# A change to a kernel

A Trainium2 kernel in raw Bass. Each change is traced through the code before it is run; then its result is given, and at the end why.

## The inputs

From the reference program:

~~~python
kernel_name = 'mk_vit_tower_d2_tok_img1024_r4_121459'
~~~

The reference program's inputs, by name, type and shape:

~~~text
x: float32 [16, 3, 96, 96]
L0_tok_W: float32 [256, 768]
L0_tok_b: float32 [256]
L0_tok_cls_token: float32 [1, 1, 256]
L0_tok_pos_enc: float32 [1, 37, 256]
L0_attn_w_up: float32 [1024, 256]
L0_attn_conv_w: float32 [512, 1, 4]
L0_attn_conv_b: float32 [512]
L0_attn_w_q: float32 [128, 4, 4]
L0_attn_w_k: float32 [128, 4, 4]
L0_attn_w_v: float32 [128, 4, 4]
L0_attn_w_ig: float32 [4, 1536]
L0_attn_b_ig: float32 [4]
L0_attn_w_fg: float32 [4, 1536]
L0_attn_b_fg: float32 [4]
L0_attn_ln_w: float32 [4, 128]
L0_attn_skip: float32 [512]
L0_attn_w_down: float32 [256, 512]
L0_ffn_router_w: float32 [256, 64]
L0_ffn_shared_gate_w: float32 [256, 128]
L0_ffn_shared_up_w: float32 [256, 128]
L0_ffn_shared_down_w: float32 [128, 256]
L0_ffn_expert_gate_k: float32 [64, 256, 128]
L0_ffn_expert_up_k: float32 [64, 256, 128]
L0_ffn_expert_down_k: float32 [64, 128, 256]
L1_attn_Wq: float32 [256, 256]
L1_attn_bq: float32 [256]
L1_attn_Wk: float32 [256, 256]
L1_attn_bk: float32 [256]
L1_attn_Wv: float32 [256, 256]
L1_attn_bv: float32 [256]
L1_attn_Wo: float32 [256, 256]
L1_ffn_w1: float32 [1024, 256]
L1_ffn_conv_w: float32 [1024, 1, 3]
L1_ffn_conv_b: float32 [1024]
L1_ffn_w2: float32 [256, 1024]
~~~

## The kernel

This version passes the check below. Parts that the changes do not touch are left out, as marked.

~~~python
from contextlib import ExitStack
import concourse.bass as bass
from concourse import mybir
F32 = mybir.dt.float32
F16 = mybir.dt.float16
BF16 = mybir.dt.bfloat16
ALU = mybir.AluOpType
ACT = mybir.ActivationFunctionType
AX = mybir.AxisListType.X
B, PATCHES, POS = 16, 36, 37
T = B * POS
HB = B // 2
HT = HB * POS
G, GT = B // 2, 2 * POS
D, DC = 256, 2
TOK_K = 6
INNER_C = 4
DH = 128
CONV = 4
E = 64
WE = 768
H1, HD1 = 16, 16
H1C = 8
SPILL = 64
PTW = 112
QH = 9
FC = 8
PARTS = ((0, 0), (0, 1), (1, 0))
MAGIC = 1.5 * 2.0 ** 23
NEG = -1.0e30
QK_SCALE = float(DH) ** -0.5
COLS = {}
# ... lines 33 to 38 left out
NCOLS = _n
def vit_tower(nc: bass.Bass, patches, tok_w, pos, cols, w_up, blocks, blocks_t, w_gates, w_down,
              w_router, w_shared, w_experts, l1_w, rope, ffn_w1, ffn_w2, out):
    with ExitStack() as ctx:
        def sb(name, shape, dt=F32):
            return ctx.enter_context(nc.sbuf_tensor(name, shape, dt))
        def sem(name):
            return ctx.enter_context(nc.semaphore(name))
        bank = [ctx.enter_context(nc.psum_tensor(f"bank{i}", [128, 512], F32)) for i in range(8)]
# ... lines 48 to 53 left out
        wdn = sb("wdn", [128, INNER_C, D])
# ... lines 55 to 61 left out
        ones = sb("ones", [128, 128])
# ... lines 63 to 67 left out
        restart_add = sb("restart_add", [INNER_C, B, POS])
        magic_col = sb("magic_col", [128, 1])
        eps_col = sb("eps_col", [128, 1])
        h = sb("h", [128, DC, T])
        xn = sb("xn", [128, DC, T])
        sq = sb("sq", [128, DC, T])
        rstd = sb("rstd", [128, T])
        root_warm = sb("root_warm", [128, 4])
        posb = sb("posb", [128, DC, POS])
        cls0 = sb("cls0", [128, DC])
        w1q = sb("w1q", [128, DC, 1024], BF16)
        w2q = sb("w2q", [128, FC, D], BF16)
        wabs = sb("wabs", [128, 2])
        wscale = sb("wscale", [128, 2])
        wmean = sb("wmean", [128, 2])
        arena = sb("arena", [128, 24064])
        where = [0]
        def take(n, start=None):
            if start is not None:
                where[0] = start
            a = where[0]
            where[0] += n
            assert where[0] <= 24064, where
            return arena[:, a:a + n]
        xm = take(INNER_C * T, 0).rearrange("p (c t) -> p c t", c=INNER_C)
        zs = take(INNER_C * T).rearrange("p (c t) -> p c t", c=INNER_C)
        xc = take(INNER_C * T).rearrange("p (c t) -> p c t", c=INNER_C)
        bd = take(12 * 128).rearrange("p (n m) -> p n m", n=12)
        bd_t = take(12 * 128).rearrange("p (n m) -> p n m", n=12)
        hst = take(INNER_C * T).rearrange("p (c t) -> p c t", c=INNER_C)
        q_hl = hst.rearrange("p c t -> p (c t)").bitcast(F16)
        k_hl = take(INNER_C * T + SPILL // 2).bitcast(F16)
        cacc = k_hl.bitcast(F32)[:, 0:INNER_C * T].rearrange("p (c t) -> p c t", c=INNER_C)
        v = take(G * 512).bitcast(F16).rearrange("p (w g m) -> p w g m", w=2, g=G)
        hraw = take(G * 512).rearrange("p (g m) -> p g m", g=G)
        lf = hraw.rearrange("p g m -> p (g m)")[0:INNER_C, 0:4 * T].rearrange("p (n t) -> p n t", n=4)
        patch_sb = arena[:, where[0] - G * 1024:where[0] - G * 1024 + TOK_K * B * PATCHES].rearrange(
            "p (k t) -> p k t", k=TOK_K)
        tokw = arena[:, where[0] - G * 1024 + TOK_K * B * PATCHES:
                     where[0] - G * 1024 + TOK_K * B * PATCHES + TOK_K * D].rearrange("p (k m) -> p k m", k=TOK_K)
        wraw1 = sb("wraw1", [128, DC, 1024])
        wraw2 = wup[:, :, :].rearrange("p a b -> p (a b)").rearrange("p (k m) -> p k m", k=FC)
# ... lines 110 to 143 left out
        gts = sb("gts", [64, T])
        arow = sb("arow", [INNER_C, T])
        rrow = sb("rrow", [INNER_C, 2, T])
        a3 = sb("a3", [96, T + SPILL], BF16)
        m3 = sb("m3", [96, T], BF16)
# ... lines 149 to 151 left out
        mrow = sb("mrow", [INNER_C, T])
        lcum = sb("lcum", [INNER_C, T])
# ... lines 154 to 160 left out
        stat = sb("stat", [GT, G * INNER_C, 6])
        mv = sb("mv", [GT, G * INNER_C, 2])
        tiny = sb("tiny", [GT, 6, G * INNER_C])
# ... lines 164 to 171 left out
        def col(name, i=0, rows=slice(0, 128)):
            a = COLS[name][0] + i
            return colp[rows, a:a + 1]
# ... lines 175 to 178 left out
        ld_bit = sem("ld_bit")
# ... lines 180 to 182 left out
        vec_step = sem("vec_step")
        act_step = sem("act_step")
        wscaled, wmean_done, wq_done = sem("wscaled"), sem("wmean_done"), sem("wq_done")
        wabs_done = sem("wabs_done")
        wmean_mm = sem("wmean_mm")
        bd_done = sem("bd_done")
        tok_mm = sem("tok_mm")
# ... lines 190 to 193 left out
        up_mm, xm_done, zs_done = sem("up_mm"), sem("xm_done"), sem("zs_done")
        conv_first, conv_done, xc_ready = sem("conv_first"), sem("conv_done"), sem("xc_ready")
        qk_mm, qkhi_done, qklo_done = sem("qk_mm"), sem("qkhi_done"), sem("qklo_done")
        gates_mm, gts_done = sem("gates_mm"), sem("gts_done")
        v_mm, v_done, vlo_done = sem("v_mm"), sem("v_done"), sem("vlo_done")
        absf_done, lnf_done, arow_done = sem("absf_done"), sem("lnf_done"), sem("arow_done")
        nrow_in, nrow_done, floor_mm = sem("nrow_in"), sem("nrow_done"), sem("floor_mm")
        s_mm, e_mm, d_done, c_done, c_split = sem("s_mm"), sem("e_mm"), sem("d_done"), sem("c_done"), sem("c_split")
        hv_mm, hraw_done, hstat_done = sem("hv_mm"), sem("hraw_done"), sem("hstat_done")
        hvar_done, hstd_done, hn_done = sem("hvar_done"), sem("hstd_done"), sem("hn_done")
        skip_done, ht_mm, hst_done, down0_mm = sem("skip_done"), sem("ht_mm"), sem("hst_done"), sem("down0_mm")
# ... lines 205 to 226 left out
        def half(x, c, hf):
            return x[:, c, hf * HT:(hf + 1) * HT]
        def images(ap):
            return ap.rearrange("p (b t) -> p b t", t=POS)
        LOOPS = E // 4 - 1
# ... lines 232 to 260 left out
        def _(pool):
            steps = [0]
            def link(ins):
                steps[0] += 1
                ins.then_inc(pool_step, 1)
                pool.wait_ge(pool_step, steps[0])
            def select(x, compare, fill, base, pattern, by, source=None):
                return pool.affine_select(out=x, in_=x if source is None else source, compare_op=compare, fill=fill,
                                          base=base, pattern=pattern, channel_multiplier=by)
# ... lines 270 to 295 left out
            link(pool.memset(restart_add[:, :, 0:1], NEG))
            pool.drain().then_inc(consts, 2)
            pool.wait_ge(ld_attn, 80)
            for dst, src in ((bd_t, blk_t), (bd, blk)):
                pool.tensor_tensor(dst.rearrange("p n (a b) -> p n a b", b=4),
                                   src[:, :, :].unsqueeze(2).broadcast_to([128, 12, 32, 4]),
                                   in_block[:, :].unsqueeze(1).unsqueeze(3).broadcast_to([128, 12, 32, 4]),
                                   ALU.mult).then_inc(bd_done, 1)
            for i, (raw, ints) in enumerate(((wraw1, w1q), (wraw2, w2q))):
                pool.wait_ge(wscaled, i + 1)
                link(pool.tensor_scalar(raw[:, :, :], raw[:, :, :], MAGIC, 1.0, ALU.subtract, ALU.min))
                pool.tensor_scalar(ints[:, :, :], raw[:, :, :], -1.0, None, ALU.max).then_inc(wq_done, 1)
            def split_low(w, slot, n):
                pool.wait_ge(whi_done, n + 1)
                pool.tensor_tensor(wlo[:, slot, :], w, whi[:, slot, :], ALU.subtract).then_inc(wlo_done, 1)
            split_low(shared_w[:, :], 3, 0)
            for e in range(3):
# ... lines 313 to 319 left out
        def _(pe):
            def layer_norm(n):
                for hf in range(2):
                    pe.wait_ge(h_ready, 4 * n + 2 * hf + 2)
                    for c in range(DC):
                        mm = pe.matmul(bank[4 + hf][:, 0:HT], mean_w[:, :], half(h, c, hf), start=c == 0, stop=c == DC - 1)
                    mm.then_inc(ln_mean, 1)
                for hf in range(2):
                    pe.wait_ge(ln_sq, 2 * n + hf + 1)
                    for c in range(DC):
                        mm = pe.matmul(bank[6 + hf][:, 0:HT], mean_w[:, :], half(sq, c, hf), start=c == 0, stop=c == DC - 1)
                    mm.then_inc(ln_var, 1)
# ... lines 332 to 344 left out
            for n in range(16):
# ... lines 346 to 348 left out
                if n >= 4:
                    pe.wait_ge((xm_done, zs_done)[n % 2], n // 2 - 1)
                for k in range(DC):
                    mm = pe.matmul(bank[n % 4][:, 0:HT], wup[:, k, m * 128:(m + 1) * 128], half(xn, k, hf),
# ... lines 353 to 363 left out
            pe.wait_ge(xm_done, 8)
            pe.wait_ge(zs_done, 8)
            for n in range(8):
                g = n
                b2 = 5 + n % 2
                if n >= 2:
                    pe.wait_ge(vlo_done, n - 1)
                for c in range(INNER_C):
                    mm = pe.matmul(bank[b2][0:GT, c * DH:(c + 1) * DH], xm[:, c, g * GT:(g + 1) * GT],
                                   bd[:, 8 + c, :], start=True, stop=True)
                mm.then_inc(v_mm, 1)
            for n in range(16):
                c, hf, kind = n // 4, (n // 2) % 2, n % 2
# ... lines 377 to 379 left out
                pe.matmul(bank[n % 4][:, 0:HT], bd[:, 4 * kind + c, :], half(xc, c, hf),
                          start=True, stop=True).then_inc(qk_mm, 1)
            pe.wait_ge(geff_done, 1)
            pe.wait_ge(vlo_done, 8)
            for hf in range(2):
                for c in range(INNER_C):
                    pe.matmul(bank[4 + hf][0:64, 0:HT], geff[:, c, :], half(xc, c, hf), start=c == 0, stop=False)
                for c in range(INNER_C):
                    mm = pe.matmul(bank[4 + hf][0:64, 0:HT], geff[:, 4 + c, :],
                                   half(xm, c, hf), start=False, stop=c == INNER_C - 1)
                mm.then_inc(gates_mm, 1)
            def scores(g):
                if g == 0:
                    pe.wait_ge(qklo_done, 16)
                if g >= 2:
                    pe.wait_ge(c_done, g - 1)
                tok = slice(g * GT, (g + 1) * GT)
                for c in range(INNER_C):
                    for i, (kw, qw) in enumerate(PARTS):
                        k_at = (kw * INNER_C + c) * T + g * GT
                        q_at = (qw * INNER_C + c) * T + g * GT
                        mm = pe.matmul(bank[g % 2][:, c * GT:(c + 1) * GT], k_hl[:, k_at:k_at + 128],
                                       q_hl[:, q_at:q_at + GT], start=i == 0, stop=i == 2)
                mm.then_inc(s_mm, 1)
                if g == 0:
                    pe.wait_ge(arow_done, 1)
                dst = bank[2 + g % 2]
                pe.matmul(dst[:, 0:INNER_C * GT], a3[0:68, g * GT:g * GT + 128], sel3[0:68, :, 0:GT], start=True, stop=False)
                for c in range(INNER_C):
                    pe.matmul(dst[:, c * GT:(c + 1) * GT], sel3[0:68, c, :], m3[0:68, tok], start=False, stop=False)
                pe.matmul(dst[:, 0:INNER_C * GT], ident_b[:, :], causal[:, :, :],
                          start=False, stop=True).then_inc(e_mm, 1)
            pe.wait_ge(consts, 2)
            scores(0)
            for g in range(G):
                if g + 1 < G:
                    scores(g + 1)
                if g == 0:
                    pe.wait_ge(nrow_done, 1)
                    for gg in range(G):
                        mm = pe.matmul(bank[7][0:GT, gg * INNER_C:(gg + 1) * INNER_C], nrow[:, gg * GT:(gg + 1) * GT],
                                       ident[0:INNER_C, 0:INNER_C], start=True, stop=True)
                    mm.then_inc(floor_mm, 1)
                    pe.wait_ge(gts_done, 2)
                pe.wait_ge(c_split, g + 1)
                if g >= 2:
                    pe.wait_ge(hstat_done, g - 1)
                    pe.wait_ge(hraw_done, g - 1)
                for c in range(INNER_C):
# ... lines 429 to 433 left out
                        mm = pe.matmul(bank[4 + g % 2][:, c * DH:(c + 1) * DH], (high, low)[cw],
                                       v[0:GT, vw, g, c * DH:(c + 1) * DH], start=i == 0, stop=i == 2)
                mm.then_inc(hv_mm, 1)
            pe.wait_ge(wabs_done, 2)
            pe.matmul(bank[3][:, 0:2], ones[:, :], wabs[:, :], start=True, stop=True).then_inc(wmean_mm, 1)
            for g in range(G):
                pe.wait_ge(hn_done, g + 1)
                if g >= 2:
                    pe.wait_ge(hst_done, g - 1)
                for c in range(INNER_C):
                    mm = pe.transpose(bank[g % 2][:, c * GT:(c + 1) * GT], hraw[0:GT, g, c * DH:(c + 1) * DH],
                                      ident[0:GT, 0:GT])
                mm.then_inc(ht_mm, 1)
            for hf in range(2):
                if hf == 0:
                    pe.wait_ge(hst_done, G)
                for m in range(DC):
                    for k in range(INNER_C):
                        mm = pe.matmul(bank[2 * hf + m][:, 0:HT], wdn[:, k, m * 128:(m + 1) * 128], half(hst, k, hf),
                                       start=k == 0, stop=k == INNER_C - 1)
                    mm.then_inc(down0_mm, 1)
            layer_norm(1)
            pe.wait_ge(ld_ffn, 32)
# ... lines 457 to 462 left out
            def into_hidden(dst, slot, at, hf, done):
                n = 0
                for k in range(DC):
                    w_at = slice(at + k * 128, at + (k + 1) * 128)
                    for w, x in ((whi, xhi), (whi, xlo), (wlo, xhi)):
                        mm = pe.matmul(dst[:, 0:HT], w[:, slot, w_at], half(x, k, hf), start=n == 0, stop=n == 5)
                        n += 1
                mm.then_inc(done, 1)
            def down(slot, hf, n, last=False):
                pe.wait_ge(alo_done, n + 1)
                s = hf
                for m in range(DC):
                    w_at = slice(512 + m * 128, 512 + (m + 1) * 128)
                    for i, (w, x) in enumerate(((whi, ahi), (whi, alo), (wlo, ahi))):
                        mm = pe.matmul(bank[2 * hf + m][:, 0:HT], w[:, slot, w_at], x[:, s, :],
                                       start=False, stop=last and i == 2, skip_group_check=True)
                mm.then_inc(down_mm, 1)
# ... lines 480 to 548 left out
            U = 3 * POS
# ... lines 550 to 565 left out
            def turn(b):
                pe.wait_ge(p_done, b // 2 + 1)
                if b >= 2:
                    pe.wait_ge(pt_done, b - 1)
                for u in range(6):
                    mm = pe.transpose(bank[2 + b % 2][0:2 * POS, 56 * u:56 * (u + 1)].bitcast(F16)[:, 0:U],
                                      ph[0:U, (b // 2) % 2, (b % 2) * 6 + u, :, :].rearrange("p w t -> p (w t)"),
                                      ident_h[0:U, 0:U])
                mm.then_inc(pt_mm, 1)
# ... lines 575 to 647 left out
        def _(a):
            def layer_norm(n):
                a.activation(root_warm[:, n:n + 1], eps_col[:, :], ACT.Sqrt)
                for hf in range(2):
                    a.wait_ge(ln_cent, 2 * n + hf + 1)
                    a.activation(sq[:, :, hf * HT:(hf + 1) * HT], xn[:, :, hf * HT:(hf + 1) * HT], ACT.Square).then_inc(ln_sq, 1)
                for hf in range(2):
                    a.wait_ge(ln_var, 2 * n + hf + 1)
                    a.activation(rstd[:, hf * HT:(hf + 1) * HT], bank[6 + hf][:, 0:HT], ACT.Sqrt,
                                 bias=eps_col[:, :]).then_inc(ln_std, 1)
            a.wait_ge(consts, 1)
            layer_norm(0)
            for n in range(8):
                a.wait_ge(up_mm, 2 * n + 2)
                hf, c = n // 4, n % 4
                a.activation(half(zs, c, hf), bank[(2 * n + 1) % 4][:, 0:HT], ACT.Silu).then_inc(zs_done, 1)
            for c in range(INNER_C):
                a.wait_ge(xm_done, 5 + c)
                a.activation(cacc[:, c, :], xm[:, c, :], ACT.Identity, bias=col("conv_b", c),
                             scale=col("conv_w", c * CONV + CONV - 1)).then_inc(conv_first, 1)
            for c in range(INNER_C):
                a.wait_ge(conv_done, c + 1)
                a.activation(xc[:, c, :], cacc[:, c, :], ACT.Silu).then_inc(xc_ready, 1)
            for g in range(G):
                a.wait_ge(v_mm, g + 1)
                if g == 0:
                    a.wait_ge(tok_mm, 4)
                a.activation(v[0:GT, 0, g, :], bank[5 + g % 2][0:GT, :], ACT.Copy).then_inc(v_done, 1)
            for n in range(16):
                c, hf, kind = n // 4, (n // 2) % 2, n % 2
                a.wait_ge(qk_mm, n + 1)
                at = c * T + hf * HT
                if kind:
                    a.activation(k_hl[:, at:at + HT], bank[n % 4][:, 0:HT], ACT.Copy).then_inc(qkhi_done, 1)
                else:
                    a.activation(q_hl[:, at:at + HT], bank[n % 4][:, 0:HT], ACT.Copy, scale=QK_SCALE).then_inc(qkhi_done, 1)
            a.wait_ge(absf_done, 1)
            a.activation(lf[:, 1, :], lf[:, 0, :], ACT.Exp, scale=-1.0).then_inc(act_step, 1)
            a.wait_ge(act_step, 1)
            a.activation(lf[:, 1, :], lf[:, 1, :], ACT.Ln, bias=ones[0:INNER_C, 0:1]).then_inc(lnf_done, 1)
            a.wait_ge(nrow_in, 1)
            a.activation(nrow[:, :], nrow[:, :], ACT.Exp, scale=-1.0).then_inc(nrow_done, 1)
            def decay(g):
                a.wait_ge(e_mm, g + 1)
                if g >= 2:
                    a.wait_ge(c_done, g - 1)
                a.activation(dmat[:, g % 2, :, :], bank[2 + g % 2][0:GT, 0:INNER_C * GT], ACT.Exp).then_inc(d_done, 1)
            decay(0)
            for g in range(G):
                if g + 1 < G:
                    decay(g + 1)
                a.wait_ge(hstat_done, g + 1)
                a.activation(hraw[0:GT, g, :], bank[4 + g % 2][0:GT, :], ACT.Copy).then_inc(hraw_done, 1)
            for c in range(INNER_C):
                a.activation(xc[:, c, :], xc[:, c, :], ACT.Copy, scale=col("skip", c)).then_inc(skip_done, 1)
            a.wait_ge(ld_bit, 64)
            for i, (raw, free) in enumerate(((wraw1, k_hl), (wraw2, q_hl))):
                a.activation(free[:, 0:2048], raw[:, :, :].rearrange("p a b -> p (a b)"), ACT.Abs,
                             accum_out=wabs[:, i:i + 1]).then_inc(wabs_done, 1)
            a.wait_ge(hvar_done, 1)
            a.activation(tiny[:, 3, :], tiny[:, 2, :], ACT.Sqrt, bias=eps_col[0:GT, :]).then_inc(hstd_done, 1)
            a.wait_ge(wmean_done, 1)
            for i, raw in enumerate((wraw1, wraw2)):
                a.activation(raw[:, :, :], raw[:, :, :], ACT.Identity, bias=magic_col[:, :],
                             scale=wscale[:, i:i + 1]).then_inc(wscaled, 1)
            layer_norm(1)
            a.wait_ge(ld_ffn, 32)
            a.activation(whi[:, 3, :], shared_w[:, :], ACT.Copy).then_inc(whi_done, 1)
            for hf in range(2):
                a.wait_ge(xn_ready, 2 + hf + 1)
                a.activation(xhi[:, :, hf * HT:(hf + 1) * HT], xn[:, :, hf * HT:(hf + 1) * HT], ACT.Copy).then_inc(xhi_done, 1)
            a.wait_ge(route_mm, 1)
            a.activation(aff[:, :, :].rearrange("p g e -> p (g e)"), bank[7][0:GT, :], ACT.Sigmoid).then_inc(aff_done, 1)
            def split_high(slot, reads):
                a.activation(whi[:, slot, :], stage[:, slot, :], ACT.Copy).then_inc(whi_done, 1)
            for e in range(3):
                if e % 2 == 0:
                    a.wait_ge(ld_stage[e // 2], 16)
                split_high(e, e)
            def silu(b, s, n):
                a.wait_ge(gate_mm, n + 1)
                a.activation(sg[:, s, :], b[:, 0:HT], ACT.Silu).then_inc(silu_done, 1)
# ... lines 730 to 766 left out
            U = 3 * POS
            def exps(n):
                a.wait_ge(sc_sub, n + 1)
                a.activation(pr[0:U, n % 2, :, :], pr[0:U, n % 2, :, :], ACT.Exp, scale=1.0 / 16.0).then_inc(sc_exp, 1)
            def outputs(b):
                a.wait_ge(pv_mm, b + 1)
                a.activation(otok[0:POS, b, :], bank[4 + b % 2][0:POS, 0:D], ACT.Copy).then_inc(ot_done, 1)
# ... lines 774 to 802 left out
        def _(d):
            steps = [0]
            def link(ins):
                steps[0] += 1
                ins.then_inc(vec_step, 1)
                d.wait_ge(vec_step, steps[0])
            def magnitude(out, x):
                return d.scalar_tensor_tensor(out=out, in0=x, scalar=-1.0, in1=x, op0=ALU.mult, op1=ALU.max)
            def layer_norm(n):
                for hf in range(2):
                    tok = slice(hf * HT, (hf + 1) * HT)
                    d.wait_ge(h_ready, 4 * n + 2 * hf + 2)
                    d.wait_ge(ln_mean, 2 * n + hf + 1)
                    d.tensor_tensor(xn[:, :, tok], h[:, :, tok],
                                    bank[4 + hf][:, 0:HT].unsqueeze(1).broadcast_to([128, DC, HT]), ALU.subtract).then_inc(ln_cent, 1)
                for hf in range(2):
                    tok = slice(hf * HT, (hf + 1) * HT)
                    d.wait_ge(ln_std, 2 * n + hf + 1)
                    link(d.reciprocal(rstd[:, tok], rstd[:, tok]))
                    d.tensor_tensor(xn[:, :, tok], xn[:, :, tok],
                                    rstd[:, tok].unsqueeze(1).broadcast_to([128, DC, HT]), ALU.mult).then_inc(xn_ready, 1)
            def add_to_h(banks, done, first):
                for hf in range(2):
                    for m in range(DC):
                        d.wait_ge(done, first + 2 * hf + m + 1)
                        d.tensor_tensor(half(h, m, hf), half(h, m, hf), banks[2 * hf + m][:, 0:HT], ALU.add).then_inc(h_ready, 1)
# ... lines 829 to 841 left out
            for n in range(8):
                hf, c = n // 4, n % 4
                d.wait_ge(up_mm, 2 * n + 1)
                d.tensor_copy(half(xm, c, hf), bank[(2 * n) % 4][:, 0:HT]).then_inc(xm_done, 1)
            d.wait_ge(geff_mm, 1)
            d.tensor_copy(geff[:, :, :].rearrange("p a b -> p (a b)"), bank[4][:, :]).then_inc(geff_done, 1)
# ... lines 848 to 854 left out
                    if back < CONV - 1:
                        link(ins)
                ins.then_inc(conv_done, 1)
            for n in range(G):
                d.wait_ge(v_done, n + 1)
                d.tensor_tensor(v[0:GT, 1, n, :], bank[5 + n % 2][0:GT, :], v[0:GT, 0, n, :], ALU.subtract).then_inc(vlo_done, 1)
            for n in range(16):
                c, hf, kind = n // 4, (n // 2) % 2, n % 2
                d.wait_ge(qkhi_done, n + 1)
                hi, lo = c * T + hf * HT, (INNER_C + c) * T + hf * HT
                if kind:
                    d.tensor_tensor(k_hl[:, lo:lo + HT], bank[n % 4][:, 0:HT], k_hl[:, hi:hi + HT], ALU.subtract).then_inc(qklo_done, 1)
                else:
                    d.scalar_tensor_tensor(out=q_hl[:, lo:lo + HT], in0=bank[n % 4][:, 0:HT], scalar=QK_SCALE,
                                           in1=q_hl[:, hi:hi + HT], op0=ALU.mult, op1=ALU.subtract).then_inc(qklo_done, 1)
            d.memset(k_hl[:, 2 * INNER_C * T:2 * INNER_C * T + SPILL], 0.0)
            for hf in range(2):
                d.wait_ge(gates_mm, hf + 1)
                d.tensor_scalar(gts[:, hf * HT:(hf + 1) * HT], bank[4 + hf][0:64, 0:HT], col("gate_b", 0, slice(0, 64)),
                                None, ALU.add).then_inc(gts_done, 1)
            d.wait_ge(gts_done, 2)
            d.tensor_scalar(lf[:, 2, :], gts[32:32 + INNER_C, :], 0.0, None, ALU.min)
            magnitude(lf[:, 0, :], gts[32:32 + INNER_C, :]).then_inc(absf_done, 1)
            d.wait_ge(lnf_done, 1)
            link(d.tensor_tensor(lf[:, 3, :], lf[:, 2, :], lf[:, 1, :], ALU.subtract))
            d.wait_ge(consts, 2)
            link(d.tensor_tensor_scan(lcum[:, :], restart_mul[:, :, :].rearrange("p b t -> p (b t)"), lf[:, 3, :], 0.0,
                                      ALU.mult, ALU.add))
            link(d.tensor_tensor(arow[:, :], gts[0:INNER_C, :], lcum[:, :], ALU.subtract))
            link(d.tensor_tensor_scan(mrow[:, :], restart_add[:, :, :].rearrange("p b t -> p (b t)"), arow[:, :], NEG,
                                      ALU.add, ALU.max))
            d.tensor_tensor(nrow[:, :], mrow[:, :], lcum[:, :], ALU.add).then_inc(nrow_in, 1)
            link(d.tensor_scalar(mrow[:, :], mrow[:, :], -1.0, None, ALU.mult))
            rows = ((arow, a3), (mrow, m3))
            for x, parts in rows:
                ins = d.tensor_copy(parts[0:INNER_C, 0:T], x[:, :])
            link(ins)
            for i, (x, parts) in enumerate(rows):
                ins = d.tensor_tensor(rrow[:, i, :], x[:, :], parts[0:INNER_C, 0:T], ALU.subtract)
            link(ins)
            for i, (x, parts) in enumerate(rows):
                ins = d.tensor_copy(parts[32:32 + INNER_C, 0:T], rrow[:, i, :])
            link(ins)
            for i, (x, parts) in enumerate(rows):
                link(d.tensor_copy(x[:, :], parts[32:32 + INNER_C, 0:T]))
                ins = d.tensor_tensor(parts[64:64 + INNER_C, 0:T], rrow[:, i, :], x[:, :], ALU.subtract)
            ins.then_inc(arow_done, 1)
            def weights(g):
                d.wait_ge(d_done, g + 1)
                d.wait_ge(s_mm, g + 1)
                d.tensor_tensor(cmat[:, g % 2, :], bank[g % 2][0:GT, 0:INNER_C * GT],
                                dmat[:, g % 2, :, :].rearrange("p c s -> p (c s)"), ALU.mult).then_inc(c_done, 1)
                d.wait_ge(c_done, g + 1)
                if g >= 2:
                    d.wait_ge(hv_mm, g - 1)
                high, low = (c_hl[:, g % 2, w, 0:INNER_C * GT] for w in range(2))
                link(d.tensor_copy(high, cmat[:, g % 2, :]))
                d.tensor_tensor(low, cmat[:, g % 2, :], high, ALU.subtract).then_inc(c_split, 1)
            weights(0)
            for g in range(G):
                if g + 1 < G:
                    weights(g + 1)
                d.wait_ge(hv_mm, g + 1)
                for c in range(INNER_C):
                    ins = d.bn_stats(stat[:, g * INNER_C + c, :], bank[4 + g % 2][0:GT, c * DH:(c + 1) * DH])
                ins.then_inc(hstat_done, 1)
            d.wait_ge(hstat_done, G)
            for n in range(G * INNER_C):
                ins = d.bn_aggr(mv[:, n, :], stat[:, n, :])
            d.wait_ge(floor_mm, 1)
            d.tensor_copy(floor_t[:, :], bank[7][0:GT, 0:G * INNER_C])
            link(d.tensor_copy(csum[:, :], bank[6][0:GT, 0:G * INNER_C]))
# ... lines 927 to 930 left out
            link(d.tensor_tensor(tiny[:, 1, :], tiny[:, 0, :], tiny[:, 0, :], ALU.mult))
            d.tensor_tensor(tiny[:, 2, :], tiny[:, 1, :], mv[:, :, 1], ALU.mult).then_inc(hvar_done, 1)
            d.wait_ge(hstd_done, 1)
            link(d.reciprocal(tiny[:, 4, :], tiny[:, 3, :]))
            link(d.tensor_tensor(tiny[:, 5, :], tiny[:, 4, :], tiny[:, 0, :], ALU.mult))
            d.wait_ge(hraw_done, G)
            for g in range(G):
                for c in range(INNER_C):
                    n = g * INNER_C + c
                    ins = d.tensor_scalar(hraw[0:GT, g, c * DH:(c + 1) * DH], hraw[0:GT, g, c * DH:(c + 1) * DH],
                                          mv[:, n, 0:1], tiny[:, 5, n:n + 1], ALU.subtract, ALU.mult)
                ins.then_inc(hn_done, 1)
            d.wait_ge(wmean_mm, 1)
            link(d.tensor_scalar(wmean[:, :], bank[3][:, 0:2], 1.0 / (D * 1024), 1e-5, ALU.mult, ALU.max))
            d.reciprocal(wscale[:, :], wmean[:, :]).then_inc(wmean_done, 1)
            d.wait_ge(skip_done, INNER_C)
            for g in range(G):
                d.wait_ge(ht_mm, g + 1)
                tok = slice(g * GT, (g + 1) * GT)
                for c in range(INNER_C):
                    ins = d.scalar_tensor_tensor(out=hst[:, c, tok], in0=bank[g % 2][:, c * GT:(c + 1) * GT],
                                                 scalar=col("ln_w", c), in1=xc[:, c, tok], op0=ALU.mult, op1=ALU.add)
                link(ins)
                d.tensor_tensor(hst[:, :, tok], hst[:, :, tok], zs[:, :, tok], ALU.mult).then_inc(hst_done, 1)
            add_to_h(bank[0:4], down0_mm, 0)
            layer_norm(1)
            for hf in range(2):
                tok = slice(hf * HT, (hf + 1) * HT)
                d.wait_ge(xhi_done, hf + 1)
                d.tensor_tensor(xlo[:, :, tok], xn[:, :, tok], xhi[:, :, tok], ALU.subtract).then_inc(xlo_done, 1)
            d.wait_ge(aff_done, 1)
            for g in range(G):
# ... lines 963 to 993 left out
            def four_experts(it):
                for j in range(4):
                    for hf in range(2):
                        r = 3 * (2 * j + hf)
                        hidden(bank[4 + (r + 1) % 4], bank[4 + (r + 2) % 4], hf, it * 8 + (2 * j + hf + 2))
# ... lines 999 to 1006 left out
            def low_part(n):
                hf, qk, m = n // 4, n // 2 % 2, n % 2
                hl = (q1_hl, k1_hl)[qk]
                d.wait_ge(rope_hi, n + 1)
                d.tensor_tensor(half(hl[:, 1], m, hf), rsum[:, n % 2, :], half(hl[:, 0], m, hf), ALU.subtract).then_inc(rope_done, 1)
# ... lines 1012 to 1041 left out
            U = 3 * POS
            def scores_of(n):
                return bank[n % 2][0:U, 0:12 * POS].rearrange("p (n t) -> p n t", t=POS)
            def subtract_max(n):
                d.wait_ge(sc_mm, n + 1)
                link(d.tensor_reduce(smx[0:U, n % 2, 0, :], scores_of(n), AX, ALU.max))
                d.tensor_tensor(pr[0:U, n % 2, :, :], scores_of(n),
                                smx[0:U, n % 2, 0, :].unsqueeze(2).broadcast_to([U, 12, POS]), ALU.subtract).then_inc(sc_sub, 1)
            def v1_low(n):
                d.wait_ge(v1hi_done, n + 1)
                d.tensor_tensor(v1[0:POS, 1, 2 * n:2 * n + 2, :], bank[4 + n % 2][0:POS, :].rearrange("p (b m) -> p b m", b=2),
                                v1[0:POS, 0, 2 * n:2 * n + 2, :], ALU.subtract).then_inc(v1lo_done, 1)
# ... lines 1054 to 1072 left out
            def token_scales(n):
                for i in range(2):
                    if i == 0:
                        d.wait_ge(amaxt_mm, n + 1)
                    ins = d.tensor_reduce(tmx[:, 4 * i:4 * i + 4], bank[4 + i][0:GT, :].rearrange("p (g f) -> p g f", g=4), AX, ALU.max)
                link(ins)
                link(d.tensor_scalar(tmx[:, :], tmx[:, :], 1e-5, None, ALU.max))
                link(d.reciprocal(tsc[:, 0, :], tmx[:, :]))
                d.tensor_scalar(tsc[:, 1, :], tmx[:, :], 1.0 / 127.0, None, ALU.mult)
                d.tensor_scalar(tsc[:, 0, :], tsc[:, 0, :], 127.0, None, ALU.mult).then_inc(tsc_done, 1)
                d.wait_ge(tsct_mm, n + 1)
                d.tensor_copy(tscT[:, :], bank[6][0:2 * G, 0:GT]).then_inc(tsct_done, 1)
            def inverse_scales(n):
                d.wait_ge(bc_mm, 2 * n + 2)
                for i in range(2):
                    ins = d.tensor_scalar(binv[:, i * HT:(i + 1) * HT], bank[6 + i][:, 0:HT], wmean[:, n:n + 1], None, ALU.mult)
                ins.then_inc(bc_done, 1)
            def quantize(dst, src, hf, done, by):
                n = src.shape[1]
                link(d.tensor_tensor(src, src, bank[4 + hf][:, 0:HT].unsqueeze(1).broadcast_to([128, n, HT]), ALU.mult))
                link(d.tensor_scalar(src, src, 127.0, -128.0, ALU.min, ALU.max))
                d.tensor_scalar(dst, src, MAGIC, MAGIC, ALU.add, ALU.subtract).then_inc(done, by)
# ... lines 1095 to 1142 left out
def _kmajor(w):
    k, m = w.shape
    return w.reshape(k // 128, 128, m).transpose(1, 0, 2)
def _columns(v):
    return v.reshape(-1, 128).T
def _rope_tables():
    import numpy as np
    freqs = np.float32(10000.0) ** (-np.arange(0, HD1, 2).astype(np.float32) / np.float32(HD1))
    ang = np.arange(POS, dtype=np.float32)[None, :] * freqs[:, None].astype(np.float32)
    f = (np.arange(128) % HD1) // 2
    sign = np.where(np.arange(128) % 2 == 0, -1.0, 1.0).astype(np.float32)[:, None]
    return np.stack([np.cos(ang)[f], np.sin(ang)[f] * sign], axis=1).astype(np.float32)
# ... lines 1155 to 1172 left out
    def expert(gate, up, down):
        n = gate.shape[0]
        rows = [w.reshape(n, 2, 128, 128).transpose(0, 2, 1, 3).reshape(n, 128, 256) for w in (gate, up)]
        return np.concatenate([*rows, down], axis=2)
# ... lines 1177 to 1187 left out
def kernel(**inputs):
    import numpy as np
    import concourse.bacc as bacc
    from concourse.bass_utils import run_bass_kernel_spmd
    nc = bacc.Bacc("TRN2", target_bir_lowering=False, num_devices=1)
    arrays = {k: np.ascontiguousarray(v) for k, v in _layouts({k: np.asarray(v) for k, v in inputs.items()}).items()}
    args = {k: nc.dram_tensor(k, v.shape, mybir.dt.from_np(v.dtype), kind="ExternalInput").ap() for k, v in arrays.items()}
    out = nc.dram_tensor("out", (128, DC, T), F32, kind="ExternalOutput").ap()
    vit_tower(nc, out=out, **args)
    r = run_bass_kernel_spmd(nc, [arrays], core_ids=[0])
    return r.results[0]["out"].transpose(2, 1, 0).reshape(B, POS, D)
~~~

## The check

Each version is built for the chip and then run in the instruction-level simulator with its race detector on. The run must end, and the outputs must be finite and agree with the reference within bounds. A version can fail by a data race, a semaphore race, a deadlock, NaN or inf, wrong values, a read of memory that it has not written, or a refusal by the build. The simulator fills memory that was never written with NaN and refuses most reads of bytes that still belong to an earlier tile.

## Change 1, to the kernel above

~~~diff
--- before.py
+++ after.py
@@ -72,7 +72,7 @@
         xn = sb("xn", [128, DC, T])
         sq = sb("sq", [128, DC, T])
         rstd = sb("rstd", [128, T])
-        root_warm = sb("root_warm", [128, 4])
+        root_warm = sb("root_warm", [128, 5])
         posb = sb("posb", [128, DC, POS])
         cls0 = sb("cls0", [128, DC])
         w1q = sb("w1q", [128, DC, 1024], BF16)
@@ -101,6 +101,7 @@
         v = take(G * 512).bitcast(F16).rearrange("p (w g m) -> p w g m", w=2, g=G)
         hraw = take(G * 512).rearrange("p (g m) -> p g m", g=G)
         lf = hraw.rearrange("p g m -> p (g m)")[0:INNER_C, 0:4 * T].rearrange("p (n t) -> p n t", n=4)
+        mid = lf[:, 0, :].bitcast(BF16).rearrange("p (n t) -> p n t", n=2)
         patch_sb = arena[:, where[0] - G * 1024:where[0] - G * 1024 + TOK_K * B * PATCHES].rearrange(
             "p (k t) -> p k t", k=TOK_K)
         tokw = arena[:, where[0] - G * 1024 + TOK_K * B * PATCHES:
@@ -197,6 +198,9 @@
         gates_mm, gts_done = sem("gates_mm"), sem("gts_done")
         v_mm, v_done, vlo_done = sem("v_mm"), sem("v_done"), sem("vlo_done")
         absf_done, lnf_done, arow_done = sem("absf_done"), sem("lnf_done"), sem("arow_done")
+        hcoef_done, hnv_done = sem("hcoef_done"), sem("hnv_done")
+        arow_in, mrow_in, gate_hi, gate_rest, gate_mid, mid_placed = (
+            sem("arow_in"), sem("mrow_in"), sem("gate_hi"), sem("gate_rest"), sem("gate_mid"), sem("mid_placed"))
         nrow_in, nrow_done, floor_mm = sem("nrow_in"), sem("nrow_done"), sem("floor_mm")
         s_mm, e_mm, d_done, c_done, c_split = sem("s_mm"), sem("e_mm"), sem("d_done"), sem("c_done"), sem("c_split")
         hv_mm, hraw_done, hstat_done = sem("hv_mm"), sem("hraw_done"), sem("hstat_done")
@@ -301,6 +305,13 @@
                                    src[:, :, :].unsqueeze(2).broadcast_to([128, 12, 32, 4]),
                                    in_block[:, :].unsqueeze(1).unsqueeze(3).broadcast_to([128, 12, 32, 4]),
                                    ALU.mult).then_inc(bd_done, 1)
+            pool.wait_ge(zs_done, 8)
+            pool.wait_ge(qk_mm, 16)
+            pool.wait_ge(gates_mm, 2)
+            for c in range(INNER_C):
+                link(pool.tensor_scalar(xc[:, c, :], xc[:, c, :], col("skip", c), None, ALU.mult))
+                link(pool.tensor_tensor(xc[:, c, :], xc[:, c, :], zs[:, c, :], ALU.mult))
+                pool.tensor_scalar(zs[:, c, :], zs[:, c, :], col("ln_w", c), None, ALU.mult).then_inc(skip_done, 1)
             for i, (raw, ints) in enumerate(((wraw1, w1q), (wraw2, w2q))):
                 pool.wait_ge(wscaled, i + 1)
                 link(pool.tensor_scalar(raw[:, :, :], raw[:, :, :], MAGIC, 1.0, ALU.subtract, ALU.min))
@@ -365,9 +376,9 @@
             pe.wait_ge(zs_done, 8)
             for n in range(8):
                 g = n
-                b2 = 5 + n % 2
-                if n >= 2:
-                    pe.wait_ge(vlo_done, n - 1)
+                b2 = 5 + n % 3
+                if n >= 3:
+                    pe.wait_ge(vlo_done, n - 2)
                 for c in range(INNER_C):
                     mm = pe.matmul(bank[b2][0:GT, c * DH:(c + 1) * DH], xm[:, c, g * GT:(g + 1) * GT],
                                    bd[:, 8 + c, :], start=True, stop=True)
@@ -402,7 +413,10 @@
                                        q_hl[:, q_at:q_at + GT], start=i == 0, stop=i == 2)
                 mm.then_inc(s_mm, 1)
                 if g == 0:
-                    pe.wait_ge(arow_done, 1)
+                    pe.wait_ge(wabs_done, 2)
+                    pe.matmul(bank[7][:, 64:66], ones[:, :], wabs[:, :], start=True, stop=True).then_inc(wmean_mm, 1)
+                    pe.wait_ge(arow_done, 2)
+                    pe.wait_ge(mid_placed, 2)
                 dst = bank[2 + g % 2]
                 pe.matmul(dst[:, 0:INNER_C * GT], a3[0:68, g * GT:g * GT + 128], sel3[0:68, :, 0:GT], start=True, stop=False)
                 for c in range(INNER_C):
@@ -434,10 +448,9 @@
                         mm = pe.matmul(bank[4 + g % 2][:, c * DH:(c + 1) * DH], (high, low)[cw],
                                        v[0:GT, vw, g, c * DH:(c + 1) * DH], start=i == 0, stop=i == 2)
                 mm.then_inc(hv_mm, 1)
-            pe.wait_ge(wabs_done, 2)
-            pe.matmul(bank[3][:, 0:2], ones[:, :], wabs[:, :], start=True, stop=True).then_inc(wmean_mm, 1)
             for g in range(G):
                 pe.wait_ge(hn_done, g + 1)
+                pe.wait_ge(hnv_done, g + 1)
                 if g >= 2:
                     pe.wait_ge(hst_done, g - 1)
                 for c in range(INNER_C):
@@ -445,8 +458,7 @@
                                       ident[0:GT, 0:GT])
                 mm.then_inc(ht_mm, 1)
             for hf in range(2):
-                if hf == 0:
-                    pe.wait_ge(hst_done, G)
+                pe.wait_ge(hst_done, G // 2 * (hf + 1))
                 for m in range(DC):
                     for k in range(INNER_C):
                         mm = pe.matmul(bank[2 * hf + m][:, 0:HT], wdn[:, k, m * 128:(m + 1) * 128], half(hst, k, hf),
@@ -665,14 +677,13 @@
                 a.wait_ge(xm_done, 5 + c)
                 a.activation(cacc[:, c, :], xm[:, c, :], ACT.Identity, bias=col("conv_b", c),
                              scale=col("conv_w", c * CONV + CONV - 1)).then_inc(conv_first, 1)
+            a.wait_ge(tok_mm, 4)
             for c in range(INNER_C):
+                for g in (2 * c, 2 * c + 1):
+                    a.wait_ge(v_mm, g + 1)
+                    a.activation(v[0:GT, 0, g, :], bank[5 + g % 3][0:GT, :], ACT.Copy).then_inc(v_done, 1)
                 a.wait_ge(conv_done, c + 1)
                 a.activation(xc[:, c, :], cacc[:, c, :], ACT.Silu).then_inc(xc_ready, 1)
-            for g in range(G):
-                a.wait_ge(v_mm, g + 1)
-                if g == 0:
-                    a.wait_ge(tok_mm, 4)
-                a.activation(v[0:GT, 0, g, :], bank[5 + g % 2][0:GT, :], ACT.Copy).then_inc(v_done, 1)
             for n in range(16):
                 c, hf, kind = n // 4, (n // 2) % 2, n % 2
                 a.wait_ge(qk_mm, n + 1)
@@ -685,6 +696,22 @@
             a.activation(lf[:, 1, :], lf[:, 0, :], ACT.Exp, scale=-1.0).then_inc(act_step, 1)
             a.wait_ge(act_step, 1)
             a.activation(lf[:, 1, :], lf[:, 1, :], ACT.Ln, bias=ones[0:INNER_C, 0:1]).then_inc(lnf_done, 1)
+            a.wait_ge(ld_bit, 64)
+            for i, (raw, free) in enumerate(((wraw1, sq), (wraw2, xn))):
+                a.activation(free[:, :, :].rearrange("p c t -> p (c t)").bitcast(F16)[:, 0:2048],
+                             raw[:, :, :].rearrange("p a b -> p (a b)"), ACT.Abs,
+                             accum_out=wabs[:, i:i + 1]).then_inc(wabs_done, 1)
+                if i == 0:
+                    a.wait_ge(arow_in, 1)
+                    a.activation(a3[0:INNER_C, 0:T], arow[:, :], ACT.Copy).then_inc(gate_hi, 1)
+            a.wait_ge(mrow_in, 1)
+            a.activation(m3[0:INNER_C, 0:T], mrow[:, :], ACT.Copy, scale=-1.0).then_inc(gate_hi, 1)
+            for i, parts in enumerate((a3, m3)):
+                a.wait_ge(gate_rest, i + 1)
+                a.activation(mid[:, i, :], rrow[:, i, :], ACT.Copy).then_inc(gate_mid, 1)
+            for i, parts in enumerate((a3, m3)):
+                a.wait_ge(gate_mid, i + 1)
+                a.activation(parts[32:32 + INNER_C, 0:T], mid[:, i, :], ACT.Copy).then_inc(mid_placed, 1)
             a.wait_ge(nrow_in, 1)
             a.activation(nrow[:, :], nrow[:, :], ACT.Exp, scale=-1.0).then_inc(nrow_done, 1)
             def decay(g):
@@ -698,18 +725,22 @@
                     decay(g + 1)
                 a.wait_ge(hstat_done, g + 1)
                 a.activation(hraw[0:GT, g, :], bank[4 + g % 2][0:GT, :], ACT.Copy).then_inc(hraw_done, 1)
-            for c in range(INNER_C):
-                a.activation(xc[:, c, :], xc[:, c, :], ACT.Copy, scale=col("skip", c)).then_inc(skip_done, 1)
-            a.wait_ge(ld_bit, 64)
-            for i, (raw, free) in enumerate(((wraw1, k_hl), (wraw2, q_hl))):
-                a.activation(free[:, 0:2048], raw[:, :, :].rearrange("p a b -> p (a b)"), ACT.Abs,
-                             accum_out=wabs[:, i:i + 1]).then_inc(wabs_done, 1)
+                if g in (1, 3):
+                    if g == 1:
+                        a.wait_ge(wmean_done, 1)
+                    i, raw = ((0, wraw1), (1, wraw2))[g // 2]
+                    a.activation(raw[:, :, :], raw[:, :, :], ACT.Identity, bias=magic_col[:, :],
+                                 scale=wscale[:, i:i + 1]).then_inc(wscaled, 1)
+            a.activation(root_warm[:, 4:5], eps_col[:, :], ACT.Sqrt)
             a.wait_ge(hvar_done, 1)
             a.activation(tiny[:, 3, :], tiny[:, 2, :], ACT.Sqrt, bias=eps_col[0:GT, :]).then_inc(hstd_done, 1)
-            a.wait_ge(wmean_done, 1)
-            for i, raw in enumerate((wraw1, wraw2)):
-                a.activation(raw[:, :, :], raw[:, :, :], ACT.Identity, bias=magic_col[:, :],
-                             scale=wscale[:, i:i + 1]).then_inc(wscaled, 1)
+            a.wait_ge(hcoef_done, 1)
+            for g in range(G):
+                for c in range(INNER_C - 1):
+                    n = g * INNER_C + c
+                    head = hraw[0:GT, g, c * DH:(c + 1) * DH]
+                    ins = a.activation(head, head, ACT.Identity, bias=tiny[:, 1, n:n + 1], scale=tiny[:, 5, n:n + 1])
+                ins.then_inc(hn_done, 1)
             layer_norm(1)
             a.wait_ge(ld_ffn, 32)
             a.activation(whi[:, 3, :], shared_w[:, :], ACT.Copy).then_inc(whi_done, 1)
@@ -855,9 +886,9 @@
                     if back < CONV - 1:
                         link(ins)
                 ins.then_inc(conv_done, 1)
-            for n in range(G):
-                d.wait_ge(v_done, n + 1)
-                d.tensor_tensor(v[0:GT, 1, n, :], bank[5 + n % 2][0:GT, :], v[0:GT, 0, n, :], ALU.subtract).then_inc(vlo_done, 1)
+                for n in (2 * c, 2 * c + 1):
+                    d.wait_ge(v_done, n + 1)
+                    d.tensor_tensor(v[0:GT, 1, n, :], bank[5 + n % 3][0:GT, :], v[0:GT, 0, n, :], ALU.subtract).then_inc(vlo_done, 1)
             for n in range(16):
                 c, hf, kind = n // 4, (n // 2) % 2, n % 2
                 d.wait_ge(qkhi_done, n + 1)
@@ -880,25 +911,24 @@
             d.wait_ge(consts, 2)
             link(d.tensor_tensor_scan(lcum[:, :], restart_mul[:, :, :].rearrange("p b t -> p (b t)"), lf[:, 3, :], 0.0,
                                       ALU.mult, ALU.add))
-            link(d.tensor_tensor(arow[:, :], gts[0:INNER_C, :], lcum[:, :], ALU.subtract))
-            link(d.tensor_tensor_scan(mrow[:, :], restart_add[:, :, :].rearrange("p b t -> p (b t)"), arow[:, :], NEG,
-                                      ALU.add, ALU.max))
+            d.tensor_tensor(arow[:, :], gts[0:INNER_C, :], lcum[:, :], ALU.subtract).then_inc(arow_in, 1)
+            d.wait_ge(arow_in, 1)
+            d.tensor_tensor_scan(mrow[:, :], restart_add[:, :, :].rearrange("p b t -> p (b t)"), arow[:, :], NEG,
+                                 ALU.add, ALU.max).then_inc(mrow_in, 1)
+            d.wait_ge(gate_hi, 1)
+            d.tensor_tensor(rrow[:, 0, :], arow[:, :], a3[0:INNER_C, 0:T], ALU.subtract).then_inc(gate_rest, 1)
+            d.wait_ge(mrow_in, 1)
+            d.wait_ge(gate_hi, 2)
+            d.scalar_tensor_tensor(out=rrow[:, 1, :], in0=mrow[:, :], scalar=-1.0, in1=m3[0:INNER_C, 0:T],
+                                   op0=ALU.mult, op1=ALU.subtract).then_inc(gate_rest, 1)
             d.tensor_tensor(nrow[:, :], mrow[:, :], lcum[:, :], ALU.add).then_inc(nrow_in, 1)
-            link(d.tensor_scalar(mrow[:, :], mrow[:, :], -1.0, None, ALU.mult))
-            rows = ((arow, a3), (mrow, m3))
-            for x, parts in rows:
-                ins = d.tensor_copy(parts[0:INNER_C, 0:T], x[:, :])
-            link(ins)
-            for i, (x, parts) in enumerate(rows):
-                ins = d.tensor_tensor(rrow[:, i, :], x[:, :], parts[0:INNER_C, 0:T], ALU.subtract)
-            link(ins)
-            for i, (x, parts) in enumerate(rows):
-                ins = d.tensor_copy(parts[32:32 + INNER_C, 0:T], rrow[:, i, :])
-            link(ins)
-            for i, (x, parts) in enumerate(rows):
-                link(d.tensor_copy(x[:, :], parts[32:32 + INNER_C, 0:T]))
-                ins = d.tensor_tensor(parts[64:64 + INNER_C, 0:T], rrow[:, i, :], x[:, :], ALU.subtract)
-            ins.then_inc(arow_done, 1)
+            for i, parts in enumerate((a3, m3)):
+                d.wait_ge(gate_rest, i + 1)
+                d.wait_ge(gate_mid, i + 1)
+                d.tensor_tensor(parts[64:64 + INNER_C, 0:T], rrow[:, i, :], mid[:, i, :], ALU.subtract).then_inc(arow_done, 1)
+            d.wait_ge(wmean_mm, 1)
+            link(d.tensor_scalar(wmean[:, :], bank[7][:, 64:66], 1.0 / (D * 1024), 1e-5, ALU.mult, ALU.max))
+            d.reciprocal(wscale[:, :], wmean[:, :]).then_inc(wmean_done, 1)
             def weights(g):
                 d.wait_ge(d_done, g + 1)
                 d.wait_ge(s_mm, g + 1)
@@ -910,6 +940,11 @@
                 high, low = (c_hl[:, g % 2, w, 0:INNER_C * GT] for w in range(2))
                 link(d.tensor_copy(high, cmat[:, g % 2, :]))
                 d.tensor_tensor(low, cmat[:, g % 2, :], high, ALU.subtract).then_inc(c_split, 1)
+            def aggregate(g):
+                d.wait_ge(hstat_done, g + 1)
+                for n in range(g * INNER_C, (g + 1) * INNER_C):
+                    ins = d.bn_aggr(mv[:, n, :], stat[:, n, :])
+                return ins
             weights(0)
             for g in range(G):
                 if g + 1 < G:
@@ -918,9 +953,9 @@
                 for c in range(INNER_C):
                     ins = d.bn_stats(stat[:, g * INNER_C + c, :], bank[4 + g % 2][0:GT, c * DH:(c + 1) * DH])
                 ins.then_inc(hstat_done, 1)
-            d.wait_ge(hstat_done, G)
-            for n in range(G * INNER_C):
-                ins = d.bn_aggr(mv[:, n, :], stat[:, n, :])
+                if g >= 1:
+                    aggregate(g - 1)
+            ins = aggregate(G - 1)
             d.wait_ge(floor_mm, 1)
             d.tensor_copy(floor_t[:, :], bank[7][0:GT, 0:G * INNER_C])
             link(d.tensor_copy(csum[:, :], bank[6][0:GT, 0:G * INNER_C]))
@@ -933,25 +968,21 @@
             d.wait_ge(hstd_done, 1)
             link(d.reciprocal(tiny[:, 4, :], tiny[:, 3, :]))
             link(d.tensor_tensor(tiny[:, 5, :], tiny[:, 4, :], tiny[:, 0, :], ALU.mult))
+            d.scalar_tensor_tensor(out=tiny[:, 1, :], in0=mv[:, :, 0], scalar=-1.0, in1=tiny[:, 5, :],
+                                   op0=ALU.mult, op1=ALU.mult).then_inc(hcoef_done, 1)
             d.wait_ge(hraw_done, G)
+            c = INNER_C - 1
             for g in range(G):
-                for c in range(INNER_C):
-                    n = g * INNER_C + c
-                    ins = d.tensor_scalar(hraw[0:GT, g, c * DH:(c + 1) * DH], hraw[0:GT, g, c * DH:(c + 1) * DH],
-                                          mv[:, n, 0:1], tiny[:, 5, n:n + 1], ALU.subtract, ALU.mult)
-                ins.then_inc(hn_done, 1)
-            d.wait_ge(wmean_mm, 1)
-            link(d.tensor_scalar(wmean[:, :], bank[3][:, 0:2], 1.0 / (D * 1024), 1e-5, ALU.mult, ALU.max))
-            d.reciprocal(wscale[:, :], wmean[:, :]).then_inc(wmean_done, 1)
+                n = g * INNER_C + c
+                d.tensor_scalar(hraw[0:GT, g, c * DH:(c + 1) * DH], hraw[0:GT, g, c * DH:(c + 1) * DH],
+                                mv[:, n, 0:1], tiny[:, 5, n:n + 1], ALU.subtract, ALU.mult).then_inc(hnv_done, 1)
             d.wait_ge(skip_done, INNER_C)
             for g in range(G):
                 d.wait_ge(ht_mm, g + 1)
                 tok = slice(g * GT, (g + 1) * GT)
-                for c in range(INNER_C):
-                    ins = d.scalar_tensor_tensor(out=hst[:, c, tok], in0=bank[g % 2][:, c * GT:(c + 1) * GT],
-                                                 scalar=col("ln_w", c), in1=xc[:, c, tok], op0=ALU.mult, op1=ALU.add)
-                link(ins)
-                d.tensor_tensor(hst[:, :, tok], hst[:, :, tok], zs[:, :, tok], ALU.mult).then_inc(hst_done, 1)
+                link(d.tensor_tensor(hst[:, :, tok], bank[g % 2][:, 0:INNER_C * GT].rearrange("p (c t) -> p c t", c=INNER_C),
+                                     zs[:, :, tok], ALU.mult))
+                d.tensor_tensor(hst[:, :, tok], hst[:, :, tok], xc[:, :, tok], ALU.add).then_inc(hst_done, 1)
             add_to_h(bank[0:4], down0_mm, 0)
             layer_norm(1)
             for hf in range(2):
~~~

### Trace

1. The diff in order.
- `root_warm` gains a column. `mid` is a BF16 view of `lf[:, 0, :]`. Eight semaphores are added.
- Pool: waits `zs_done` 8, `qk_mm` 16, `gates_mm` 2, then rewrites `xc` and `zs`, incrementing `skip_done`.
- PE: v uses banks 5, 6, 7 (`5 + n % 3`); the `wabs` matmul moves to `bank[7][:, 64:66]` in `scores(0)`; `arow_done` 2 and `mid_placed` 2 are awaited; `hnv_done` is added; the down projection waits `hst_done` at `G // 2 * (hf + 1)`.
- ACT: v copies are interleaved with `xc`; the Abs passes use `sq` and `xn` as scratch; the gate splits move here; weight scaling runs at g = 1 and 3; heads 0 to 2 are normalised here.
- Vector: `vlo` is interleaved, gate rows are shortened, `wmean` is earlier, `aggregate` is per group, head 3 stays, and the hst formula has two operations.

2. Could `mid` be overwritten or stale? ACT's Exp reads `lf[:, 0, :]` and ACT waits `act_step` 1 before going on, so its bytes are free. T = 592 fp32 gives 1184 BF16, which is 2 × 592. The later `hraw` writes over it follow ACT's wait on `e_mm`, and PE waited `arow_done` 2 and `mid_placed` 2 before that matmul. Every reader of `mid` is therefore finished.

3. Pool rewriting `xc` and `zs`: the readers of `xc` are the q/k and gate matmuls, closed by `qk_mm` 16 and `gates_mm` 2. The two `link` calls order scale, product and the `zs` update. Vector waits `skip_done` 4. Algebra: (ht·ln_w + xc·skip)·zs equals ht·(zs·ln_w) + xc·skip·zs. All operands are in SBUF, as GpSimd needs.

4. Can the three v banks deadlock? n = 0, 1, 2 take banks 5, 6, 7 freely. n = 3 needs `vlo_done` 1, which Vector gives after `conv_done` 1 and `v_done` 1. ACT gives `v_done` 1 and 2 before waiting `conv_done` 1. For c = 2, ACT needs v_mm 6, whose matmul (n = 5) needs `vlo_done` 3; Vector produces it in c = 1 after `v_done` 3, which ACT gave in c = 1. The last, n = 7, needs `vlo_done` 5, from Vector's c = 2. No cycle. Bank 7 was last read in `layer_norm(0)`, which precedes the `up_mm` matmuls through `rstd` and `xn`.

5. Gate chain: Vector gives `arow_in`; ACT gives `gate_hi` 1; Vector has issued the scan and gives `gate_rest` 1; ACT passes `mrow_in`, gives `gate_hi` 2; Vector gives `gate_rest` 2; ACT fills `mid`; Vector and ACT place low and middle rows. It completes without a cycle. ACT's writes to `a3` follow `arow_in`, which Vector reaches only after `consts` 2. `m3` uses scale −1 and `rrow[:, 1, :]` uses −mrow − m3, so the signs agree, and `nrow` uses the unnegated `mrow`.

6. Scratch `sq` and `xn`: each holds 1184 fp32, or 2368 F16, above 2048. ACT has already passed `up_mm` 16, so the up matmuls have read `xn`, and `ln_var` 2 closed `sq`. The DMA behind `ld_bit` is left out, so its start condition is not guessed at.

7. Bank 7 is shared by the weight mean and the floor. Vector reads `bank[7][:, 64:66]` after `wmean_mm`. PE later writes columns 0:32 of bank 7 after `nrow_done` 1. Does anything order the read first? `nrow_done` depends on `nrow_in`, issued before that read; `scores(1)` waits on neither `c_done` nor `wmean_done`; the `c_split` wait comes after the floor matmuls. Nothing orders it. The bytes differ but the bank and quadrants coincide, and the Trainium skill's PSUM page says to guard by bank × quadrant, not address. This is a possible bank conflict; the intervening score matmuls make an actual overlap unlikely.

8. Normalisation on ACT: `hcoef_done` carries `tiny[:, 1, :]` = −mean·scale and `tiny[:, 5, :]`, so the result equals (x − mean)·scale. The old `tiny[:, 1, :]` reader is closed by `hvar_done` through `hstd_done`. Does ACT see its own last `hraw` copy? The later Sqrt raises `hstd_done`, Vector waits on it and raises `hcoef_done`, and ACT waits on that; ACT is a FIFO engine, so the copy is complete. ACT takes heads 0 to 2, Vector head 3, and PE waits for both semaphores.

9. Transposes and down projection, run by hand. PE: `for g in range(G)`, `if g >= 2: pe.wait_ge(hst_done, g - 1)`, then transposes into `bank[g % 2]`.
- g = 0, 1: banks 0, 1, no `hst_done` wait.
- g = 4: bank 0, `hst_done` 3.
- g = 6: bank 0, `hst_done` 5.
- g = 7: bank 1, `hst_done` 6.
After the loop PE knows only that Vector finished groups 0 to 5. Groups 6 and 7 sit unread in banks 0 and 1.

10. The next PE instruction is now `pe.wait_ge(hst_done, G // 2 * (hf + 1))`. With hf = 0 this is 4, already met by the 6 just awaited. Operand data is sound: HT = 296 tokens equals four groups of 74. The destination is `bank[2 * hf + m][:, 0:HT]`, so m = 0 writes bank 0, columns 0:296, and m = 1 writes bank 1.

11. Vector's reader for g = 6 is `d.tensor_tensor(hst[:, :, tok], bank[g % 2][:, 0:INNER_C * GT]..., zs[:, :, tok], ALU.mult)`: bank 0, columns 0:296, the very same bytes. It raises `hst_done` to 7 only afterwards. Could another wait hold PE? Between the last transpose and the first down matmul there is only the wait for 4. `hn_done`, `hnv_done` and `skip_done` say nothing of these reads. The removed `pe.wait_ge(hst_done, G)` was what covered them. PE may overwrite group 6 before or during its read; group 7 in bank 1 is exposed likewise.

12. For hf = 1, banks 2 and 3 are written after `hst_done` 8, and their decay reads ended earlier. `add_to_h` waits `down0_mm`, so it adds no fault.

13. Weighing: the race in steps 10 and 11 exists on every schedule, since no semaphore relates the down matmul's write to the group 6 and 7 reads of identical PSUM bytes. The bank 7 sharing is reached earlier in the program, yet on disjoint columns and perhaps unreported; it falls in the same class. Wrong values would follow, but the detector should report the unordered accesses first. The forecast is a data race.

Verdict before the run: it fails with a data race (chance of passing: 3 in 100).

### Result

The version failed with a data race.

~~~text
PsumBankConflict: PSUM bank conflict (core 0): PE WRITE(bank7) and the earlier DVE READ(bank7) both use PSUM bank 7, partitions 0-31, and nothing orders them: the earlier instruction is DVE instruction #76 and engine PE is only synchronized with DVE instructions through #75.
Prior Instruction I-3311 : DVE TensorScalarPtr wait:S[wmean_mm]>=1 out=[dt.float32@wmean_set:[[2, 128], [1, 2]]] in=[dt.float32@bank7_set+64:[[512, 128], [1, 2]], 0.000003814697265625, 0.00001] op0=AluOpType.mult reverse0=False op1=AluOpType.max reverse1=False apply_transpose=False is_tensor_scalar_addr=False is_scalar_tensor_tensor=False is_tensor_tensor_scan=False negate_second_output=False  update:S[vec_step]++1
Current Instruction I-479 :  PE Matmult wait:S[nrow_done]>=1 out=[dt.float32@bank7_set:[[512, 74], [1, 4]]] in=[dt.float32@ident_set:[[128, 4], [1, 4]], dt.float32@nrow_set:[[592, 4], [1, 74]]] start_tensor_calc=True stop_tensor_calc=True tile_size=(32, 128) tile_position=(0, 0) 
~~~

## Trying a fix

Step 7 found the bank 7 conflict: PE's `nrow_done` matmul against DVE #76, the `wmean_mm` read at +64; PE must await `wmean_done`. Steps 9 to 11 found the same slip in banks 0 and 1; swapping the down projection's bank pairs keeps the early half.

~~~diff
--- before.py
+++ after.py
@@ -430,4 +430,5 @@
                     scores(g + 1)
                 if g == 0:
+                    pe.wait_ge(wmean_done, 1)
                     pe.wait_ge(nrow_done, 1)
                     for gg in range(G):
@@ -462,5 +463,5 @@
                 for m in range(DC):
                     for k in range(INNER_C):
-                        mm = pe.matmul(bank[2 * hf + m][:, 0:HT], wdn[:, k, m * 128:(m + 1) * 128], half(hst, k, hf),
+                        mm = pe.matmul(bank[2 * (1 - hf) + m][:, 0:HT], wdn[:, k, m * 128:(m + 1) * 128], half(hst, k, hf),
                                        start=k == 0, stop=k == INNER_C - 1)
                     mm.then_inc(down0_mm, 1)
@@ -984,5 +985,5 @@
                                      zs[:, :, tok], ALU.mult))
                 d.tensor_tensor(hst[:, :, tok], hst[:, :, tok], xc[:, :, tok], ALU.add).then_inc(hst_done, 1)
-            add_to_h(bank[0:4], down0_mm, 0)
+            add_to_h(bank[2:4] + bank[0:2], down0_mm, 0)
             layer_norm(1)
             for hf in range(2):
~~~

`wmean_done` follows the linked bank 7 read, and its producer needs only `scores(0)`, so no cycle forms. Half 0 now writes banks 2 and 3, whose decay reads `c_split` 8 closes; half 1 writes banks 0 and 1 after `hst_done` 8. `add_to_h` reads the same order. The main risk is a left-out DMA or later phase that relied on an order this change moved. Chance of passing: 80 in 100.

The patched version passed the check.

The pass confirms the patched version as a whole in the simulator; no run tested either hunk alone, and it was not run on a chip. It cures both faults and keeps the early half. PE gives up overlap of the floor matmul with the mean's read and reciprocal. "Needs only `scores(0)`" is false: the producer also follows ACT's `gate_hi` and `gate_mid`. In the printed lines neither of those waits for the floor matmul, so still no cycle forms. "PE must await `wmean_done`" is too strong: the first fault would also be mended by a bank for the mean whose next PE write already comes after the mean's read through other waits. Restoring the `hst_done` G wait before hf = 0 would mend the second fault, but it would give up the early half.

## Why change 1 failed

The deciding rule, in the message and in the Trainium skill's PSUM page, is order per bank and 32-partition quadrant, not per address. Before the change the mean sat in `bank[3][:, 0:2]`, apart from the floor. The skill page says a TensorE write and a VectorE read that overlap in one bank and quadrant raise `PSUM_COLLISION` and can return wrong data; how often they overlap was not measured.

The trace in hindsight. The forecast was right, but its leading cause was not the reported one. Step 7 decided the case: it found this exact pair and the missing order.

Step 13 is false in "perhaps unreported": the simulator stopped on bank 7, at PE's earlier floor matmul. Its ranking of the down projection above the bank 7 pair misled, since both pairs are equally unordered.

Steps 9 to 11 hold by the code, but the failing run stopped before that second fault.

Step 6 left the DMA behind `ld_bit` open.

To carry over. When a matmul result moves into a PSUM bank and quadrant that another matmul writes later, look for waits, direct or through other engines, that put the read of the result before that write, even where the columns are disjoint. When a full-count wait is lowered, recheck the unread banks it also protected.
